# A change to a kernel

A Trainium2 kernel in raw Bass. Each change is traced through the code before it is run; then its result is given, and at the end why.

## The inputs

From the reference program:

~~~python
kernel_name = 'mk_prb_d1_jaxref_r4_d58d8e'
_drawn_inputs = setup_inputs
def setup_inputs(seed: int=0):
    np.random.seed(seed)
    _w = jnp.asarray
    def _L0_attn_setup():
        import jax, jax.numpy as jnp
        import numpy as np
        D_MODEL = 256
        N_HEADS = 16
        D_HEAD = D_MODEL // N_HEADS
        SEQ = 1024
        BATCH = 1
        key = jax.random.key(seed)
        kx, kq, kk, kv, ko = jax.random.split(key, 5)
        scale = (1.0 / D_MODEL) ** 0.5
        return {'x': jax.random.normal(kx, (BATCH, SEQ, D_MODEL), dtype=jnp.float32), 'W_Q': jax.random.normal(kq, (D_MODEL, D_MODEL), dtype=jnp.float32) * scale, 'W_K': jax.random.normal(kk, (D_MODEL, D_MODEL), dtype=jnp.float32) * scale, 'W_V': jax.random.normal(kv, (D_MODEL, D_MODEL), dtype=jnp.float32) * scale, 'W_o': jax.random.normal(ko, (D_MODEL, D_MODEL), dtype=jnp.float32) * scale}
    _L0_attn_in = _L0_attn_setup()
    def _L0_ffn_setup():
        import jax, jax.numpy as jnp
        import numpy as np
        E = 16
        F_C = 2.0
        D = 256
        I = 4 * D
        IS = 2 * D
        B, S = (4, 256)
        key = jax.random.key(seed)
        ks = jax.random.split(key, 8)
        w = 0.02
        return {'hidden_states': jax.random.normal(ks[0], (B, S, D), dtype=jnp.float32), 'gate_w': jax.random.normal(ks[1], (E, D), dtype=jnp.float32) * w, 'Wg': jax.random.normal(ks[2], (E, I, D), dtype=jnp.float32) * w, 'Wu': jax.random.normal(ks[3], (E, I, D), dtype=jnp.float32) * w, 'Wd': jax.random.normal(ks[4], (E, D, I), dtype=jnp.float32) * w, 'Sg': jax.random.normal(ks[5], (IS, D), dtype=jnp.float32) * w, 'Su': jax.random.normal(ks[6], (IS, D), dtype=jnp.float32) * w, 'Sd': jax.random.normal(ks[7], (D, IS), dtype=jnp.float32) * w}
    _L0_ffn_in = _L0_ffn_setup()
    _d = {'L0_attn_x': _L0_attn_in['x'], 'L0_attn_W_Q': _L0_attn_in['W_Q'], 'L0_attn_W_K': _L0_attn_in['W_K'], 'L0_attn_W_V': _L0_attn_in['W_V'], 'L0_attn_W_o': _L0_attn_in['W_o'], 'L0_ffn_gate_w': _L0_ffn_in['gate_w'], 'L0_ffn_Wg': _L0_ffn_in['Wg'], 'L0_ffn_Wu': _L0_ffn_in['Wu'], 'L0_ffn_Wd': _L0_ffn_in['Wd'], 'L0_ffn_Sg': _L0_ffn_in['Sg'], 'L0_ffn_Su': _L0_ffn_in['Su'], 'L0_ffn_Sd': _L0_ffn_in['Sd']}
    _x0 = _d['L0_attn_x']
    _d['L0_attn_x'] = jax.random.normal(jax.random.fold_in(jax.random.key(seed), 1), (1, 4096, 256), dtype=_x0.dtype)
    del _x0
    return _d
def setup_inputs(seed=0):
    import zlib
    import numpy as np
    out = dict(_drawn_inputs(seed))
    spreads = {}
    factors = {'L0_ffn_gate_w': 8.0,
     'L0_ffn_Wg': 8.0,
     'L0_ffn_Wu': 8.0,
     'L0_ffn_Wd': 8.0,
     'L0_attn_W_Q': 8.0,
     'L0_attn_W_K': 8.0,
     'L0_attn_W_V': 8.0,
     'L0_attn_W_o': 8.0,
     'L0_ffn_Sg': 8.0,
     'L0_ffn_Su': 8.0,
     'L0_ffn_Sd': 8.0}
    for name, (base, spread) in spreads.items():
        noise = np.random.default_rng([zlib.crc32(name.encode()), seed]).standard_normal(out[name].shape)
        drawn = base * np.exp(spread * noise) if base else spread * noise
        out[name] = jnp.asarray(drawn.astype(out[name].dtype))
    for name, factor in factors.items():
        out[name] = (out[name] * factor).astype(out[name].dtype)
    return out
~~~

## The kernel

This version passes the check below. Parts that the changes do not touch are left out, as marked.

~~~python
import concourse.bass as bass
from concourse import mybir
from contextlib import ExitStack
F32 = mybir.dt.float32
F32R = mybir.dt.float32r
BF16 = mybir.dt.bfloat16
I32 = mybir.dt.int32
U32 = mybir.dt.uint32
ACT = mybir.ActivationFunctionType
ALU = mybir.AluOpType
AX = mybir.AxisListType
P = 128
T = 4096
D = 256
DC = D // P
H = 16
DH = D // H
E = 16
CAP = 2 * T // E
IE = 4 * D
IS = 2 * D
NT = T // P
GT = 512
NG = T // GT
TG = GT // P
VW = 32
HG = 4
NHG = H // HG
TERMS = [(0, 0), (0, 1), (1, 0), (1, 1), (0, 2), (2, 0)]
KR = len(TERMS) * DH
KM = KR + 3
TW = D + E
NEG = -1e30
EPS = 1e-5
class Core:
    def __init__(self, nc, ctx):
        self.nc, self.ctx = nc, ctx
    def sb(self, name, shape, dt=F32):
        return self.ctx.enter_context(self.nc.sbuf_tensor(name, shape, dt))
    def bank(self, name, dt=F32, n=1):
        return self.ctx.enter_context(self.nc.psum_tensor(name, [P, 512 * n], dt))
    def sem(self, name):
        return self.ctx.enter_context(self.nc.semaphore(name))
class Chain:
    def __init__(self, eng, sem, per=0, i=0):
        self.eng, self.sem, self.n, self.first = eng, sem, 0, (i * per if per else 0)
        self.per = per
    def __call__(self, ins):
        self.n += 1
        ins.then_inc(self.sem, 1)
        self.eng.wait_ge(self.sem, self.first + self.n)
    def done(self):
        assert not self.per or self.n == self.per, self.n
def wait_alone(k, eng, sem, value):
    eng.wait_ge(sem, value)
    eng.sem_inc(k.s_alone[eng.engine], 1)
def constants(nc, k):
    k.identf = k.sb("identf", [P, P])
    k.identb = k.sb("identb", [P, P], BF16)
    k.before = k.sb("before", [P, P], BF16)
    k.onesf = k.sb("onesf", [P, P])
    k.onesb = k.sb("onesb", [P, P], BF16)
    k.maskqk = k.sb("maskqk", [P, P], BF16)
    k.maskkq = k.sb("maskkq", [P, P], BF16)
    s = k.sem("s_const")
    with nc.Block() as block:
        @block.gpsimd
        def _(eng):
            fills = [(k.identf, 0.0), (k.identb, 0.0), (k.onesf, 1.0), (k.onesb, 1.0), (k.before, 1.0),
                     (k.maskqk, 0.0), (k.maskkq, 0.0)]
            for buf, v in fills:
                eng.memset(buf[:, :], v).then_inc(s, 1)
            eng.wait_ge(s, len(fills))
            for buf, op, base, ch, st, fill in [
                (k.identf, ALU.not_equal, 0, 1, -1, 1.0),
                (k.identb, ALU.not_equal, 0, 1, -1, 1.0),
                (k.before, ALU.is_gt, 0, -1, 1, 0.0),
                (k.maskqk, ALU.is_ge, 0, 1, -1, NEG),
                (k.maskkq, ALU.is_ge, 0, -1, 1, NEG),
            ]:
                eng.affine_select(out=buf[:, :], in_=buf[:, :], pattern=[[st, P]], compare_op=op, fill=fill,
                                  base=base, channel_multiplier=ch).then_inc(s, 1)
def project(nc, k, x, wq, wk, wv, gate):
    ctx = ExitStack()
    c = Core(nc, ctx)
    with ctx:
        X = [c.sb(f"p_x{s}", [P, TG, D]) for s in range(2)]
        XN = [c.sb(f"p_xn{s}", [P, TG, D]) for s in range(2)]
        XS = [c.sb(f"p_xs{s}", [P, DC, GT]) for s in range(2)]
        WQK = c.sb("p_wqk", [P, 2, DC, D])
        WVG = c.sb("p_wvg", [P, DC, D + E])
        VP = [c.sb(f"p_v{s}", [P, TG, H, VW]) for s in range(2)]
        PTS = [c.sb(f"p_parts{s}", [P, 4, 3, GT], BF16) for s in range(2)]
        R = c.sb("p_rest", [P, 4, GT])
        ST = c.sb("p_st", [P, TG, 6])
        MV = c.sb("p_mv", [P, TG, 2])
        VE = c.sb("p_ve", [P, TG])
        SD = c.sb("p_sd", [P, TG])
        Y0 = c.sb("p_y0", [P, TG])
        Y1 = c.sb("p_y1", [P, TG])
        RS = c.sb("p_rs", [P, TG])
        pT = [c.bank(f"p_pt{n}") for n in range(2)]
        pV = [c.bank(f"p_pv{n}") for n in range(2)]
        pQ = [c.bank(f"p_pq{n}") for n in range(4)]
# ... lines 105 to 114 stand in the diff
        xg = x.rearrange("a (g k p) d -> (a g) p k d", k=TG, p=P)
        tabg = k.table.rearrange("(g k p) w -> g p k w", k=TG, p=P)
        vdg = k.vd.rearrange("(g k p) w -> g p k w", k=TG, p=P)
        with nc.Block() as block:
            @block.sync
            def _(eng):
                for s in range(2):
                    eng.dma_start(X[s][:, :, :], xg[s]).then_inc(s_x[s], 16)
                for n, w in enumerate((wq, wk)):
# ... lines 124 to 154 stand in the diff
            def _(eng):
                ch = Chain(eng, s_dve)
                for s in range(2):
                    ch(eng.memset(VP[s][:, :, :, :], 0.0))
                for s in range(2):
                    ch(eng.memset(VP[s][:, :, :, DH:DH + 1], 1.0))
                base = ch.n
                NORM = TG + 1 + 5
                def norm(i, s):
                    g = 2 * i + s
                    eng.wait_ge(s_x[s], 16 * i + 16)
                    for t in range(TG):
                        last = eng.bn_stats(ST[:, t, :], X[s][:, t, :])
                        last.then_inc(s_dve, 1)
                    first = base + g * NORM
                    wait_alone(k, eng, s_dve, first + TG)
                    for t in range(TG):
                        last = eng.bn_aggr(MV[:, t, :], ST[:, t, :])
                    last.then_inc(s_dve, 1)
                    eng.wait_ge(s_dve, first + TG + 1)
                    eng.tensor_scalar(VE[:, :], MV[:, :, 1], EPS, None, ALU.add).then_inc(s_ve, 1)
                    eng.wait_ge(s_sd, g + 1)
                    n = [first + TG + 1]
                    def link(ins):
                        n[0] += 1
                        ins.then_inc(s_dve, 1)
                        eng.wait_ge(s_dve, n[0])
                    link(eng.reciprocal(Y0[:, :], SD[:, :]))
                    link(eng.tensor_tensor(Y1[:, :], Y0[:, :], Y0[:, :], ALU.mult))
                    link(eng.tensor_tensor(Y1[:, :], Y1[:, :], VE[:, :], ALU.mult))
                    link(eng.tensor_scalar(Y1[:, :], Y1[:, :], -0.5, 1.5, ALU.mult, ALU.add))
                    link(eng.tensor_tensor(RS[:, :], Y0[:, :], Y1[:, :], ALU.mult))
                    for t in range(TG):
                        last = eng.tensor_scalar(XN[s][:, t, :], X[s][:, t, :], MV[:, t, 0:1], RS[:, t:t + 1],
# ... lines 189 to 195 stand in the diff
                        eng.wait_ge(s_v, 4 * g + t + 1)
                        ps = pV[t % 2]
                        eng.tensor_copy(k.SC[:, :, bass.ds(4 * g + t, 1)].rearrange("p e o -> p (e o)"),
# ... lines 199 to 204 stand in the diff
                        eng.scalar_tensor_tensor(out=R[:, m, :], in0=pQ[m][:, :], scalar=0.25 if m < 2 else 1.0,
                                                 in1=PTS[s][:, m, 0, :], op0=ALU.mult,
                                                 op1=ALU.subtract).then_inc(s_r, 1)
                for s in range(2):
                    eng.sem_inc(s_vst[s], 16)
                norm(0, 0)
                norm(0, 1)
# ... lines 212 to 223 stand in the diff
                    eng.sem_inc(s_pst[s], 64)
# ... lines 225 to 237 stand in the diff
                        eng.wait_ge(s_qk, 4 * g + m + 1)
                        eng.mul(PTS[s][:, m, 0, :], pQ[m][:, :], 0.25 if m < 2 else 1.0).then_inc(s_hi, 1)
                    for m in range(4):
                        eng.wait_ge(s_r, 4 * g + m + 1 + 4)
# ... lines 242 to 252 stand in the diff
                def group(i, s):
                    g = 2 * i + s
                    for m in range(4):
                        eng.wait_ge(s_mid, 4 * g + m + 1)
                        eng.tensor_tensor(PTS[s][:, m, 2, :], R[:, m, :], PTS[s][:, m, 1, :],
                                          ALU.subtract).then_inc(s_lo, 1)
                with eng.Fori(0, NG // 2) as i:
                    for s in range(2):
# ... lines 261 to 293 stand in the diff
        k.TH = k.sb("r_th", [P, E], I32)
        k.BIT = k.sb("r_bit", [P, E], I32)
        k.CAND = k.sb("r_cand", [P, E], I32)
        k.GE = k.sb("r_ge", [P, E, NT], BF16)
        k.CN = k.sb("r_cn", [P, E])
        k.MK = k.sb("r_mk", [P, E], I32)
        k.RUN = k.sb("r_run", [P, E, NT])
        k.IOTA = k.sb("r_iota", [P, 32])
        k.PCOL = k.sb("r_pcol", [P, 1])
        k.TROW = k.sb("r_trow", [P, NT])
        k.ZB = k.sb("r_zb", [P, 512], BF16)
        k.s_cn = k.sem("r_scn")
        k.s_bis = k.sem("r_bis")
        self.MX = k.sb("r_mx", [P, NT])
        self.ST = k.sb("r_st", [P, NT, E])
        self.s_d, self.s_lg, self.s_exp, self.s_dq, self.s_st, self.s_io = (
            k.sem(f"r_{n}") for n in ("d", "lg", "exp", "dq", "sst", "io"))
    def gpsimd(self, eng):
        k = self.k
        eng.iota(k.IOTA[:, :], [[1, 32]], base=0, channel_multiplier=0, allow_small_or_imprecise_dtypes=True)
        eng.iota(k.PCOL[:, :], [[1, 1]], base=0, channel_multiplier=1, allow_small_or_imprecise_dtypes=True)
        eng.iota(k.TROW[:, :], [[P, NT]], base=0, channel_multiplier=0, allow_small_or_imprecise_dtypes=True)
        eng.memset(k.ZB[:, :], 0.0)
        eng.memset(k.RUN[:, :, :], 1.0).then_inc(self.s_io, 1)
        eng.wait_ge(self.s_io, 1)
        eng.memset(k.RUN[:, :, 0:1], 0.0)
    def scalar(self, eng):
        eng.wait_ge(self.s_lg, 1)
        eng.activation(self.k.SC[:, :, :], self.k.SC[:, :, :], ACT.Exp).then_inc(self.s_exp, 1)
    def sync(self, eng):
        eng.wait_ge(self.s_st, 1)
        eng.dma_start(self.k.table.rearrange("(t p) w -> p t w", p=P)[:, :, D:TW],
                      self.ST[:, :, :]).then_inc(self.s_dq, 16)
    def vector(self, eng):
        k, MX, ST, SC = self.k, self.MX, self.ST, self.k.SC
        ch = Chain(eng, self.s_d)
        by_t = SC[:, :, :].rearrange("p e t -> p t e")
        wide = MX[:, None, :].to_broadcast([P, E, NT])
        ch(eng.tensor_reduce(MX[:, :], by_t, AX.X, ALU.max))
        eng.tensor_tensor(SC[:, :, :], SC[:, :, :], wide, ALU.subtract).then_inc(self.s_lg, 1)
        eng.wait_ge(self.s_exp, 1)
        ch(eng.tensor_reduce(MX[:, :], by_t, AX.X, ALU.add))
        ch(eng.reciprocal(MX[:, :], MX[:, :]))
        ch(eng.tensor_tensor(SC[:, :, :], SC[:, :, :], wide, ALU.mult))
        eng.tensor_copy(ST[:, :, :], by_t).then_inc(self.s_st, 1)
        ch(eng.memset(k.TH[:, :], 0))
        ch(eng.memset(k.BIT[:, :], 1 << 30))
        count(eng, k, ch)
def count(eng, k, step):
    step(eng.tensor_tensor(k.CAND[:, :], k.TH[:, :], k.BIT[:, :], ALU.bitwise_or))
    step(eng.tensor_tensor(k.GE[:, :, :], k.SC[:, :, :],
                           k.CAND[:, :, None].bitcast(F32).to_broadcast([P, E, NT]), ALU.is_ge))
    eng.tensor_reduce(k.CN[:, :], k.GE[:, :, :], AX.X, ALU.add).then_inc(k.s_cn, 1)
    step(eng.tensor_scalar(k.BIT[:, :], k.BIT[:, :], 1, None, ALU.logical_shift_right))
class Lists:
    def __init__(self, c, k):
        self.k = k
        self.ABV = c.sb("l_abv", [P, E, NT], BF16)
        self.EQU = c.sb("l_equ", [P, E, NT], BF16)
        self.N = c.sb("l_n", [P, E])
        self.SA = c.sb("l_sa", [P, E, NT])
        self.SE = c.sb("l_se", [P, E, NT])
        self.SLI = c.sb("l_sli", [P, E, NT], I32)
        self.HII = c.sb("l_hii", [P, E, NT], I32)
        self.LOI = c.sb("l_loi", [P, E, NT], I32)
        self.HI = c.sb("l_hi", [P, E, NT])
        self.LO = c.sb("l_lo", [P, E, NT])
        self.OHI = [c.sb(f"l_ohi{s}", [P, E, 2, 16], BF16) for s in range(2)]
        self.ONE = [c.sb(f"l_one{s}", [P, E, 16], BF16) for s in range(2)]
        self.OLO = [c.sb(f"l_olo{s}", [P, E, 32], BF16) for s in range(2)]
        self.IDF = c.sb("l_idf", [P, 512])
        self.IDU = c.sb("l_idu", [16, E * 32], U32)
        self.s_d, self.s_msk, self.s_pre, self.s_slot, self.s_one, self.s_oh, self.s_ohf = (
            c.sem(f"l_{n}") for n in ("d", "msk", "pre", "slot", "sone", "oh", "ohf"))
        self.s_acc, self.s_idf, self.s_fin, self.s_ids, self.s_dq = (
            c.sem(f"l_{n}") for n in ("acc", "sidf", "fin", "ids", "dq"))
    def slots_dve(self, eng, banks):
        k, flat = self.k, lambda b: b[:, :, :].rearrange("p e t -> p (e t)")
        ch = Chain(eng, self.s_d)
        th = k.TH[:, :, None].bitcast(F32).to_broadcast([P, E, NT])
# ... lines 374 to 391 left out
        eng.sem_inc(self.s_slot, 1)
        eng.sem_inc(self.s_ohf, 2)
# ... lines 394 to 401 left out
    def rows_dve(self, eng, t, s):
        k = self.k
        eng.wait_ge(self.s_ohf, t + 1)
        eng.tensor_tensor(self.ONE[s][:, :, :], k.IOTA[:, None, 0:16].to_broadcast([P, E, 16]),
                          self.HI[:, :, bass.ds(t, 1)].to_broadcast([P, E, 16]), ALU.is_equal).then_inc(self.s_one, 1)
        eng.tensor_tensor(self.OLO[s][:, :, :], k.IOTA[:, None, :].to_broadcast([P, E, 32]),
                          self.LO[:, :, bass.ds(t, 1)].to_broadcast([P, E, 32]), ALU.is_equal)
        eng.wait_ge(self.s_one, t + 1)
        eng.tensor_scalar(self.OHI[s][:, :, 0, :], self.ONE[s][:, :, :], k.PCOL[:, 0:1], None, ALU.mult)
        eng.tensor_scalar(self.OHI[s][:, :, 1, :], self.ONE[s][:, :, :], k.TROW[:, bass.ds(t, 1)], None,
# ... lines 412 to 420 left out
    def finish_pe(self, eng, acc, out):
# ... lines 422 to 426 left out
        for f in range(4):
            for a in range(2):
                col = 32 * f + 16 * a
                last = eng.matmul(out[0:16, f * P:(f + 1) * P], k.identf[:, col:col + 16],
# ... lines 431 to 443 left out
def attend(nc, k):
    ctx = ExitStack()
    c = Core(nc, ctx)
    NQ = T // GT
# ... lines 448 to 452 left out
    with ctx:
        KT = c.sb("a_k", [KM, HG, T], BF16)
        QT = [c.sb(f"a_q{n}", [KM, HG, GT], BF16) for n in range(5)]
        V = c.sb("a_v", [P, NKB, HG * VW])
        PR = [c.sb(f"a_p{n}", [P, HG, GT]) for n in range(2)]
# ... lines 458 to 461 left out
        OT = [c.sb(f"a_ot{n}", [P, GT]) for n in range(2)]
# ... lines 463 to 486 left out
        def weight(u):
            if u[0] == "unit":
                return (GT if u[4] < u[1] else (u[3] + 1) * P) + 64
            return {"max": 1200, "out": 1000, "bit": 2000}[u[0]]
        def plan():
# ... lines 492 to 496 left out
            width = [GT - max(0, b - NB * j) * P for j in range(NQ) for b in range(BLOCKS[j])]
# ... lines 498 to 524 left out
        def fetch_q(eng, g, j):
            for n, (tq, _) in enumerate(TERMS):
                eng.dma_start(QT[SLOT[j]][n * DH:(n + 1) * DH, :, :],
                              qv[0, tq, :, bass.ds(g * HG, HG), j * GT:(j + 1) * GT]).then_inc(s_q[SLOT[j]], 16)
        def fetch_kv(eng, g, n):
            for m, (_, tk) in enumerate(TERMS):
                eng.dma_start(KT[m * DH:(m + 1) * DH, :, n * GT:(n + 1) * GT],
                              qv[1, tk, :, bass.ds(g * HG, HG), n * GT:(n + 1) * GT]).then_inc(s_kv[n], 16)
            eng.dma_start(V[:, n * NB:(n + 1) * NB, :],
                          vv[:, n * NB:(n + 1) * NB, bass.ds(g * HG * VW, HG * VW)]).then_inc(s_kv[n], 16)
        KV = 16 * (len(TERMS) + 1)
        QS = 16 * len(TERMS)
        def store_rows(eng, g, j):
            wait_alone(k, eng, s_mf, g * PER + F + USES.index(("out", j)) + 1 + 3)
            eng.dma_start(av[:, j * NB:(j + 1) * NB, bass.ds(g * HG * DH, HG * DH)],
# ... lines 540 to 548 left out
        with nc.Block() as block:
            @block.sync
            def _(eng):
# ... lines 552 to 558 left out
                for n in range(2):
                    eng.sem_inc(s_as[n], 16)
                with eng.Fori(0, NHG) as g:
# ... lines 562 to 593 left out
            def _(eng):
                def use(g, n, u):
                    ps = pM[n % 3]
                    eng.wait_ge(s_mb, (g * PER + F if g is not None else 0) + n + 1)
                    if u[0] == "unit":
                        _, j, h, r, kc = u
                        w = GT if kc < j else (r + 1) * P
                        eng.tensor_reduce(MP[j % 2][:, h * NB + r, kc:kc + 1], ps[:, 0:w], AX.X,
# ... lines 602 to 628 left out
                def rows(g, n, u):
                    if u[0] == "unit" and u[1:] == (u[1],) + units(u[1])[-1]:
                        j = u[1]
                        eng.wait_ge(s_mf, (g * PER + F if g is not None else 0) + n + 1 + 3)
                        eng.tensor_reduce(NM[j % 2][:, :], MP[j % 2][:, :, 0:j + 1], AX.X, ALU.max,
                                          negate=True).then_inc(s_nm, 1)
                soft.vector(eng)
                for n, u in enumerate(FIRST):
                    use(None, n, u)
                    rows(None, n, u)
                with eng.Fori(0, NHG) as g:
                    for n, u in enumerate(USES):
                        use(g, n, u)
                        rows(g, n, u)
            @block.scalar
            def _(eng):
                soft.scalar(eng)
                with eng.Fori(0, NHG) as g:
                    n = 0
                    for j in range(NQ):
                        for b in range(NB * (j + 1)):
                            off = max(0, b - NB * j) * P
                            for a in range(2):
                                eng.wait_ge(s_st, g * 2 * ALL + 2 * n + a + 1)
                                eng.wait_ge(s_pv, g * ALL + n + 1)
                                eng.activation(PR[b % 2][:, 2 * a:2 * a + 2, off:GT],
                                               pS[a][:, :].rearrange("p (h n) -> p h n", h=2)[:, :, off:GT],
# ... lines 656 to 658 left out
                        eng.copy(OT[j % 2][:, :], pO[:, :]).then_inc(s_ev, 1)
            @block.tensor
            def _(eng):
                def use(g, n, u):
# ... lines 663 to 669 left out
                    if u[0] == "unit":
                        _, j, h, r, kc = u
                        w = GT if kc < j else (r + 1) * P
                        q = QT[SLOT[j]][0:KR, h, r * P:(r + 1) * P]
                        last = eng.matmul(ps[:, 0:w], q, KT[0:KR, h, kc * GT:kc * GT + w], start=True, stop=kc < j)
# ... lines 675 to 679 left out
                    elif u[0] == "max":
                        eng.wait_ge(s_nm, turned(g, u[1]) + 1)
                        last = eng.transpose(ps[0:HG * NB, 0:P], NM[u[1] % 2][:, :], k.identf[:, :])
                    else:
                        eng.wait_ge(s_ev, g * NQ + u[1] + 2)
                        for r in range(NB):
                            last = eng.transpose(ps[:, r * P:(r + 1) * P], OT[u[1] % 2][:, r * P:(r + 1) * P],
                                                 k.identf[:, :])
# ... lines 688 to 691 left out
                eng.sem_inc(s_mf, 3)
                eng.sem_inc(s_pv, 2)
                eng.sem_inc(s_ex, 2)
                eng.sem_inc(s_ev, 1)
# ... lines 696 to 698 left out
                with eng.Fori(0, NHG) as g:
                    n = [0]
                    blk = 0
                    def scores(j, b, blk, a):
                        off = max(0, b - NB * j) * P
                        eng.wait_ge(s_ex, g * 2 * ALL + 2 * blk + a - 2 + 1 + 2)
                        for h in (2 * a, 2 * a + 1):
                            col = (h % 2) * GT
                            last = eng.matmul(pS[a][:, col + off:col + GT], KT[0:KM, h, b * P:(b + 1) * P],
                                              QT[SLOT[j]][0:KM, h, off:GT], start=True, stop=b < NB * j)
# ... lines 709 to 712 left out
                    def product(j, b, blk):
# ... lines 714 to 717 left out
                        for h in range(HG):
                            last = eng.matmul(pO[h * VW:(h + 1) * VW, off:GT], V[:, b, h * VW:(h + 1) * VW],
                                              PR[b % 2][:, h, off:GT], start=b == 0, stop=b == NB * j + NB - 1,
# ... lines 721 to 741 left out
class Network:
    def __init__(self, c, name, IC):
        self.IC = IC
        self.G = [c.sb(f"{name}_g{s}", [P, GT]) for s in range(2)]
        self.HT = [c.sb(f"{name}_h{s}", [P, IC, GT]) for s in range(2)]
# ... lines 747 to 751 left out
    def act(self, eng, n, before=lambda ic: None):
# ... lines 753 to 757 left out
    def dve(self, eng, n, s, beside=lambda ic: None):
# ... lines 759 to 763 left out
    def up(self, eng, n, ic, wg, wu, rhs):
        eng.wait_ge(self.s_h, n * self.IC + ic + 1)
        for ps, w in ((self.pG, wg), (self.pU, wu)):
            for d in range(DC):
                last = eng.matmul(ps[ic % 2][:, :], w(d, ic), rhs(d), start=d == 0, stop=d == DC - 1)
        last.then_inc(self.s_gu, 1)
    def rows(self, eng, lhs, rhs, first=False, last=False):
        for t in range(TG):
            ins = eng.matmul(self.pO[t // 2][:, (t % 2) * D:(t % 2 + 1) * D], lhs(t), rhs,
                             start=first and t % 2 == 0, stop=last, skip_group_check=True)
        return ins
    def down(self, eng, n, s, ic, wd, first, last):
        eng.wait_ge(self.s_h, n * self.IC + ic + 1 + 2)
        ins = self.rows(eng, lambda t: self.HT[s][:, ic, t * P:(t + 1) * P], wd(ic), first, last)
        if last:
            ins.then_inc(self.s_o, 1)
def mix(nc, k, x, wo, sg, su, sd, out):
# ... lines 781 to 783 left out
    with ctx:
        net = Network(c, "m", IC)
        WG = c.sb("m_wg", [P, DC, IS])
        WU = c.sb("m_wu", [P, DC, IS])
        WD = c.sb("m_wd", [P, IC, D])
        WO = c.sb("m_wo", [P, DC, D])
        X = [c.sb(f"m_x{s}", [P, TG, D]) for s in range(2)]
        A = [c.sb(f"m_a{s}", [P, TG, D]) for s in range(2)]
        AT = [c.sb(f"m_at{s}", [P, DC, GT]) for s in range(2)]
        O = [c.sb(f"m_o{s}", [P, TG, D]) for s in range(2)]
        pT = c.bank("m_pt")
# ... lines 795 to 801 left out
        xg = x.rearrange("a (g k p) d -> (a g) p k d", k=TG, p=P)
        og = out.rearrange("a (g k p) d -> (a g) p k d", k=TG, p=P)
        ag = k.attn.rearrange("(g k p) d -> g p k d", k=TG, p=P)
        with nc.Block() as block:
            @block.sync
            def _(eng):
                def fetch(g, s):
                    eng.dma_start(A[s][:, :, :], ag[g]).then_inc(s_in[s], 16)
                    eng.dma_start(X[s][:, :, :], xg[g]).then_inc(s_in[s], 16)
# ... lines 811 to 814 left out
                for s in range(2):
                    eng.sem_inc(s_out[s], 16)
# ... lines 817 to 819 left out
                with eng.Fori(0, NG // 2 - 1) as i:
# ... lines 821 to 823 left out
                for s in range(2):
                    store(NG // 2 - 1, s)
                lists.finish_sync(eng)
                for s in range(2):
                    eng.wait_ge(s_out[s], 16 * (NG // 2 + 1))
            @block.scalar
            def _(eng):
                with eng.Fori(0, NG // 2) as i:
                    for s in range(2):
                        g = 2 * i + s
                        def rows(d):
                            if d < DC:
                                eng.wait_ge(s_t, DC * g + d + 1)
                                eng.copy(AT[s][:, d, :], pT[:, :]).then_inc(s_at, 1)
                        net.act(eng, g, rows)
            @block.vector
            def _(eng):
                lists.slots_dve(eng, sums)
                with eng.Fori(0, NG // 2) as i:
                    for s in range(2):
# ... lines 844 to 848 left out
                        for t in range(TG):
                            eng.tensor_tensor(O[s][:, t, :], X[s][:, t, :],
                                              net.pO[t // 2][:, (t % 2) * D:(t % 2 + 1) * D],
                                              ALU.add).then_inc(net.s_oe, 1)
                lists.finish_dve(eng, pI, pT)
            @block.tensor
            def _(eng):
                eng.sem_inc(net.s_h, 2)
                eng.sem_inc(net.s_oe, TG)
                eng.sem_inc(s_at, 1)
                lists.slots_pe(eng, sums, pI)
                eng.wait_ge(s_w, 64)
                with eng.Fori(0, NG // 2) as i:
                    for s in range(2):
                        g = 2 * i + s
                        rhs = lambda d: k.XT[:, d, bass.ds(g * GT, GT)]
# ... lines 865 to 867 left out
                        for d in range(DC):
                            eng.wait_ge(s_at, DC * g + d + 1)
                            for t in range(TG):
                                last = eng.transpose(pT[:, t * P:(t + 1) * P], A[s][:, t, d * P:(d + 1) * P],
                                                     k.identf[:, :])
                            last.then_inc(s_t, 1)
                            net.up(eng, g, d, wg, wu, rhs)
                        eng.wait_ge(s_at, DC * (g + 1) + 1)
                        eng.wait_ge(net.s_oe, TG * g + TG)
                        for d in range(DC):
                            net.rows(eng, lambda t: AT[s][:, d, t * P:(t + 1) * P], WO[:, d, :], first=d == 0)
# ... lines 879 to 883 left out
                lists.finish_pe(eng, pI, pT)
def experts(nc, k, wg, wu, wd, out):
# ... lines 886 to 891 left out
    with ctx:
        WGU = [c.sb(f"e_wgu{s}", [P, 2, DC, IE]) for s in range(2)]
        WD = [c.sb(f"e_wd{s}", [P, IC, D]) for s in range(2)]
        WGUP = c.sb("e_wgup", [P, IC, 2, 2 * DC, P], F32R)
        WDP = c.sb("e_wdp", [P, IC, 2, D], F32R)
        XG = [[c.sb(f"e_x{s}{t}", [P, TW]) for t in range(TG)] for s in range(2)]
        XT = [c.sb(f"e_xt{s}", [P, DC, 2, GT], F32R) for s in range(2)]
        G = [c.sb(f"e_g{n}", [P, GT]) for n in range(2)]
        HF = [c.sb(f"e_hf{n}", [P, GT]) for n in range(2)]
        HP = [c.sb(f"e_hp{n}", [P, 2, GT], F32R) for n in range(4)]
        W4 = [c.sb(f"e_w{s}", [P, TG]) for s in range(2)]
        Y = [[c.sb(f"e_y{s}{t}", [P, D]) for t in range(TG)] for s in range(2)]
        IG = [c.sb(f"e_ig{s}", [P, TG], U32) for s in range(2)]
        IY = [c.sb(f"e_iy{s}", [P, TG], U32) for s in range(2)]
        pT = [c.bank(f"e_pt{n}") for n in range(DC)]
# ... lines 907 to 918 left out
        rows = out.rearrange("a t d -> (a t) d")
# ... lines 920 to 924 left out
        def ahead(i, s, ic):
# ... lines 926 to 928 left out
        with nc.Block() as block:
            @block.sync
            def _(eng):
# ... lines 932 to 941 left out
                with eng.Fori(0, E // 2) as i:
# ... lines 943 to 955 left out
            def _(eng):
                def gather(i, s):
                    wait_alone(k, eng, s_ig[s], 16 * i + 16)
                    for t in range(TG):
                        eng.indirect_dma_start(out=XG[s][t][:, :], out_offset=None, in_=k.table[:, :],
                                               in_offset=bass.IndirectOffsetOnAxis(ap=IG[s][:, t:t + 1], axis=0)
# ... lines 962 to 964 left out
                with eng.Fori(0, E // 2) as i:
                    for s in range(2):
# ... lines 967 to 972 left out
                        for t in range(TG):
                            eng.indirect_dma_start(out=rows, out_offset=bass.IndirectOffsetOnAxis(
# ... lines 975 to 977 left out
                        eng.sem_inc(s_add, 1)
# ... lines 979 to 981 left out
            def _(eng):
                def high_gate_up(i, s, ic):
# ... lines 984 to 987 left out
                    eng.copy(WGUP[:, ic, HIGH, :, :], gate_up(s, ic)).then_inc(s_guh, 1)
                def high_down(i, s, ic):
                    eng.copy(WDP[:, ic, HIGH, :], WD[s][:, ic, :]).then_inc(s_dh, 1)
                def tokens(e, s, d):
                    if d == 0:
                        eng.wait_ge(s_t, e + 1)
                    eng.copy(XT[s][:, d, HIGH, :], pT[d][:, :]).then_inc(s_xh, 1)
# ... lines 995 to 997 left out
                for d in range(DC):
                    tokens(0, 0, d)
                with eng.Fori(0, E // 2) as i:
                    for s in range(2):
                        e = 2 * i + s
                        for ic in range(IC):
# ... lines 1004 to 1007 left out
                            high_gate_up(*ahead(i, s, ic))
                            eng.wait_ge(s_h, m + 1 + 2)
                            eng.copy(HP[ic % 4][:, HIGH, :], HF[ic % 2][:, :]).then_inc(s_hh, 1)
                            high_down(*ahead(i, s, ic))
                            if ic == IC - 2:
                                for d in range(DC):
                                    tokens(e + 1, 1 - s, d)
            @block.vector
            def _(eng):
# ... lines 1017 to 1026 left out
                def tokens(e, s):
                    for d in range(DC):
                        eng.wait_ge(s_xh, DC * e + d + 1)
                        eng.tensor_tensor(XT[s][:, d, LOW, :], pT[d][:, :], XT[s][:, d, HIGH, :].bitcast(F32),
# ... lines 1031 to 1035 left out
                with eng.Fori(0, E // 2) as i:
                    for s in range(2):
                        e = 2 * i + s
                        eng.wait_ge(s_g[s], 64 * i + 64)
                        for t in range(TG):
                            last = eng.tensor_copy(W4[s][:, t:t + 1], XG[s][t][:, bass.ds(e + D, 1)])
                        last.then_inc(s_w4, 1)
                        for ic in range(IC):
# ... lines 1044 to 1047 left out
                            low_gate_up(*ahead(i, s, ic))
# ... lines 1049 to 1051 left out
                            low_down(*ahead(i, s, ic))
# ... lines 1053 to 1057 left out
                        for t in range(TG):
                            eng.tensor_scalar(Y[s][t][:, :], pO[t // 2][:, (t % 2) * D:(t % 2 + 1) * D],
                                              W4[s][:, t:t + 1], None, ALU.mult).then_inc(s_oe, 1)
            @block.tensor
            def _(eng):
                def turn(i, e, s):
                    eng.wait_ge(s_g[s], 64 * i + 64)
                    eng.wait_ge(s_xl, DC * e + DC)
                    for d in range(DC):
                        for t in range(TG):
                            last = eng.transpose(pT[d][:, t * P:(t + 1) * P], XG[s][t][:, d * P:(d + 1) * P],
                                                 k.identf[:, :])
                    last.then_inc(s_t, 1)
                def up(i, s, ic):
# ... lines 1072 to 1074 left out
                    for w, ps in enumerate((pG, pU)):
                        for n, (d, (a, b)) in enumerate((d, ab) for d in range(DC) for ab in PAIRS):
                            last = eng.matmul(ps[ic % 2][:, :], WGUP[:, ic, a, w * DC + d, :], XT[s][:, d, b, :],
                                              start=n == 0, stop=n == DC * len(PAIRS) - 1)
                    last.then_inc(s_gu, 1)
                def down(i, s, ic):
# ... lines 1081 to 1083 left out
                    for t in range(TG):
                        for n, (a, b) in enumerate(PAIRS):
                            last = eng.matmul(pO[t // 2][:, (t % 2) * D:(t % 2 + 1) * D],
# ... lines 1087 to 1090 left out
                eng.sem_inc(s_h, 2)
                eng.sem_inc(s_oe, TG)
                eng.sem_inc(s_xl, DC)
                eng.sem_inc(s_add, 2)
                eng.sem_inc(s_dn, IC)
                turn(0, 0, 0)
                with eng.Fori(0, E // 2) as i:
                    for s in range(2):
                        e = 2 * i + s
                        eng.wait_ge(s_xl, DC * (e + 1) + DC)
# ... lines 1101 to 1103 left out
                        for ic in range(IC):
                            if ic + 2 < IC:
                                up(i, s, ic + 2)
                            if ic == IC - 4:
                                turn(i + s, e + 1, 1 - s)
                            down(i, s, ic)
def program(nc, x, wq, wk, wv, wo, gate, wg, wu, wd, sg, su, sd, out):
    with ExitStack() as ctx:
        k = Core(nc, ctx)
        k.table = nc.dram_tensor("gather_table", (T, TW), F32, kind="Internal").ap()
        k.qkd = nc.dram_tensor("qk_parts", (2, 3, D, T), BF16, kind="Internal").ap()
        k.vd = nc.dram_tensor("v_padded", (T, H * VW), F32, kind="Internal").ap()
        k.attn = nc.dram_tensor("attention", (T, D), F32, kind="Internal").ap()
# ... lines 1117 to 1120 left out
        with ExitStack() as inner:
            k.ctx = inner
            k.XT = k.sb("xn_t", [P, DC, T])
# ... lines 1124 to 1129 left out
def kernel(**inputs):
# ... lines 1131 to 1152 left out
    out = nc.dram_tensor("out", (1, T, D), F32, kind="ExternalOutput").ap()
# ... lines 1154 to 1156 left out
~~~

## The check

Each version is built for the chip and then run in the instruction-level simulator with its race detector on. The run must end, and the outputs must be finite and agree with the reference within bounds. A version can fail by a data race, a semaphore race, a deadlock, NaN or inf, wrong values, a read of memory that it has not written, or a refusal by the build. The simulator fills memory that was never written with NaN and refuses most reads of bytes that still belong to an earlier tile.

## Change 1, to the kernel above

~~~diff
--- before.py
+++ after.py
@@ -105,10 +105,9 @@
         s_w = c.sem("p_w")
         s_x = [c.sem(f"p_sx{s}") for s in range(2)]
         s_ve, s_sd, s_xn, s_dve = (c.sem(f"p_{n}") for n in ("ve", "sd", "xn_", "dve"))
-        s_tab = c.sem("p_tab")
-        s_tr, s_xs, s_qk, s_v, s_vev = (c.sem(f"p_{n}") for n in ("tr", "xs", "qk", "v", "vev"))
+        s_tab = [c.sem(f"p_tab{s}") for s in range(2)]
+        s_tr, s_xs, s_xt, s_qk, s_v, s_vev = (c.sem(f"p_{n}") for n in ("tr", "xs", "sxt", "qk", "v", "vev"))
         s_hi, s_r, s_mid, s_lo = (c.sem(f"p_{n}") for n in ("hi", "r", "mid", "lo"))
-        s_xt = [c.sem(f"p_xt{s}") for s in range(2)]
         s_vst = [c.sem(f"p_vst{s}") for s in range(2)]
         s_pst = [c.sem(f"p_pst{s}") for s in range(2)]
         s_vp = c.sem("p_vp")
@@ -124,31 +123,34 @@
                     eng.dma_start(WQK[:, n, :, :], w.rearrange("(c p) n -> p c n", p=P)).then_inc(s_w, 16)
                 eng.dma_start(WVG[:, :, 0:D], wv.rearrange("(c p) n -> p c n", p=P)).then_inc(s_w, 16)
                 eng.dma_start(WVG[:, :, D:D + E], gate.rearrange("(c p) n -> p c n", p=P)).then_inc(s_w, 16)
-                for s in range(2):
-                    eng.sem_inc(s_xt[s], 16)
-                def group(i, s, load):
+                def load(g, s):
+                    wait_alone(k, eng, s_xn, g - 1)
+                    eng.dma_start(X[s][:, :, :], xg[g]).then_inc(s_x[s], 16)
+                def table(g, s):
+                    wait_alone(k, eng, s_xn, g + 1)
+                    eng.dma_start(tabg[g][:, :, 0:D], XN[s][:, :, :]).then_inc(s_tab[s], 16)
+                def group(i, s, loads, tables):
                     g = 2 * i + s
-                    if load:
-                        wait_alone(k, eng, s_xn, g + 1)
-                        eng.dma_start(X[s][:, :, :], xg[g + 2]).then_inc(s_x[s], 16)
-                    wait_alone(k, eng, s_xn, g + 1)
-                    eng.dma_start(tabg[g][:, :, 0:D], XN[s][:, :, :]).then_inc(s_tab, 16)
-                    wait_alone(k, eng, s_xs, 2 * (g + 1) + 2)
-                    eng.dma_start(k.XT[:, :, bass.ds(g * GT, GT)], XS[s][:, :, :]).then_inc(s_xt[s], 16)
                     wait_alone(k, eng, s_vev, 4 * (g + 1) + 2)
                     eng.dma_start(vdg[g], VP[s][:, :, :, :].rearrange("p k h w -> p k (h w)")).then_inc(s_vst[s], 16)
+                    if loads:
+                        load(g + 3, 1 - s)
+                    if tables:
+                        table(g + 2, s)
                     for m in range(4):
                         wait_alone(k, eng, s_lo, 4 * g + m + 1 + 4)
                         eng.dma_start(k.qkd[m // 2, :, (m % 2) * P:(m % 2 + 1) * P, bass.ds(g * GT, GT)]
                                       .rearrange("t r n -> r t n"), PTS[s][:, m, :, :]).then_inc(s_pst[s], 16)
-                with eng.Fori(0, NG // 2 - 1) as i:
-                    for s in range(2):
-                        group(i, s, True)
-                for s in range(2):
-                    group(NG // 2 - 1, s, False)
-                eng.wait_ge(s_tab, 16 * NG)
-                for s in range(2):
-                    eng.wait_ge(s_xt[s], 16 * (NG // 2) + 16)
+                table(0, 0)
+                load(2, 0)
+                table(1, 1)
+                with eng.Fori(0, NG // 2 - 2) as i:
+                    for s in range(2):
+                        group(i, s, True, True)
+                for n in range(NG - 4, NG):
+                    group(n // 2, n % 2, n + 3 < NG, n + 2 < NG)
+                for s in range(2):
+                    eng.wait_ge(s_tab[s], 16 * (NG // 2))
                     eng.wait_ge(s_pst[s], 64 * (NG // 2) + 64)
                     eng.wait_ge(s_vst[s], 16 * (NG // 2) + 16)
             @block.vector
@@ -189,7 +191,7 @@
                                                  ALU.subtract, ALU.mult)
                         if t == TG - 1:
                             last.then_inc(s_xn, 1)
-                def evacuate(i, s):
+                def values(i, s):
                     g = 2 * i + s
                     eng.wait_ge(s_vst[s], 16 * i + 16)
                     for t in range(TG):
@@ -199,6 +201,8 @@
                                         ps[:, D:D + E])
                         eng.tensor_copy(VP[s][:, t, :, 0:DH],
                                         ps[:, 0:D].rearrange("p (h d) -> p h d", h=H)).then_inc(s_vev, 1)
+                def rest(i, s):
+                    g = 2 * i + s
                     for m in range(4):
                         eng.wait_ge(s_hi, 4 * g + m + 1)
                         eng.wait_ge(s_lo, 4 * g + m + 1)
@@ -212,12 +216,14 @@
                 with eng.Fori(0, NG // 2 - 1) as i:
                     for s in range(2):
                         g = 2 * i + s
+                        values(i, s)
                         eng.wait_ge(s_tr, g + 1)
-                        eng.wait_ge(s_tab, 16 * g + 16)
+                        eng.wait_ge(s_tab[s], 16 * i + 16)
                         norm(i + 1, s)
-                        evacuate(i, s)
-                for s in range(2):
-                    evacuate(NG // 2 - 1, s)
+                        rest(i, s)
+                for s in range(2):
+                    values(NG // 2 - 1, s)
+                    rest(NG // 2 - 1, s)
             @block.scalar
             def _(eng):
                 for s in range(2):
@@ -225,13 +231,17 @@
                 def root(g):
                     eng.wait_ge(s_ve, g + 1)
                     eng.activation(SD[:, :], VE[:, :], ACT.Sqrt).then_inc(s_sd, 1)
-                def group(i, s, ahead):
-                    g = 2 * i + s
+                def rows(g, s):
                     eng.wait_ge(s_tr, g + 1)
-                    eng.wait_ge(s_xt[s], 16 * i + 16)
                     for d in range(DC):
                         eng.copy(XS[s][:, d, :], pT[d][:, :]).then_inc(s_xs, 1)
+                    for d in range(DC):
+                        eng.copy(k.XT[:, d, bass.ds(g * GT, GT)], pT[d][:, :]).then_inc(s_xt, 1)
+                def group(i, s, ahead, roots):
+                    g = 2 * i + s
                     if ahead:
+                        rows(g + 1, 1 - s)
+                    if roots:
                         root(g + 2)
                     eng.wait_ge(s_pst[s], 64 * i + 64)
                     for m in range(4):
@@ -242,11 +252,12 @@
                         eng.copy(PTS[s][:, m, 1, :], R[:, m, :]).then_inc(s_mid, 1)
                 root(0)
                 root(1)
+                rows(0, 0)
                 with eng.Fori(0, NG // 2 - 1) as i:
                     for s in range(2):
-                        group(i, s, True)
-                for s in range(2):
-                    group(NG // 2 - 1, s, False)
+                        group(i, s, True, True)
+                for s in range(2):
+                    group(NG // 2 - 1, s, s == 0, False)
             @block.gpsimd
             def _(eng):
                 eng.sem_inc(s_lo, 4)
@@ -261,33 +272,41 @@
                         group(i, s)
             @block.tensor
             def _(eng):
-                eng.sem_inc(s_xs, 2)
+                eng.sem_inc(s_xt, 2)
                 eng.sem_inc(s_vev, 2)
                 eng.sem_inc(s_r, 4)
+                def turn(g, s):
+                    eng.wait_ge(s_xn, g + 1)
+                    eng.wait_ge(s_xt, 2 * g + 2)
+                    for d in range(DC):
+                        for t in range(TG):
+                            last = eng.transpose(pT[d][:, t * P:(t + 1) * P], XN[s][:, t, d * P:(d + 1) * P],
+                                                 k.identf[:, :])
+                    last.then_inc(s_tr, 1)
+                def group(i, s, ahead):
+                    g = 2 * i + s
+                    eng.wait_ge(s_xs, 2 * (g + 1))
+                    for t in range(TG):
+                        eng.wait_ge(s_vev, 4 * g + t + 1)
+                        for d in range(DC):
+                            last = eng.matmul(pV[t % 2][:, 0:D + E], XS[s][:, d, t * P:(t + 1) * P],
+                                              WVG[:, d, :], start=d == 0, stop=d == DC - 1)
+                        last.then_inc(s_v, 1)
+                    if ahead:
+                        turn(g + 1, 1 - s)
+                    for m in range(4):
+                        eng.wait_ge(s_r, 4 * g + m + 1)
+                        for d in range(DC):
+                            last = eng.matmul(pQ[m][:, :], WQK[:, m // 2, d, (m % 2) * P:(m % 2 + 1) * P],
+                                              XS[s][:, d, :], start=d == 0, stop=d == DC - 1)
+                        last.then_inc(s_qk, 1)
+                turn(0, 0)
                 eng.wait_ge(s_w, 64)
-                with eng.Fori(0, NG // 2) as i:
-                    for s in range(2):
-                        g = 2 * i + s
-                        eng.wait_ge(s_xn, g + 1)
-                        eng.wait_ge(s_xs, 2 * g + 2)
-                        for d in range(DC):
-                            for t in range(TG):
-                                last = eng.transpose(pT[d][:, t * P:(t + 1) * P], XN[s][:, t, d * P:(d + 1) * P],
-                                                     k.identf[:, :])
-                        last.then_inc(s_tr, 1)
-                        eng.wait_ge(s_xs, 2 * (g + 1) + 2)
-                        for t in range(TG):
-                            eng.wait_ge(s_vev, 4 * g + t + 1)
-                            for d in range(DC):
-                                last = eng.matmul(pV[t % 2][:, 0:D + E], XS[s][:, d, t * P:(t + 1) * P],
-                                                  WVG[:, d, :], start=d == 0, stop=d == DC - 1)
-                            last.then_inc(s_v, 1)
-                        for m in range(4):
-                            eng.wait_ge(s_r, 4 * g + m + 1)
-                            for d in range(DC):
-                                last = eng.matmul(pQ[m][:, :], WQK[:, m // 2, d, (m % 2) * P:(m % 2 + 1) * P],
-                                                  XS[s][:, d, :], start=d == 0, stop=d == DC - 1)
-                            last.then_inc(s_qk, 1)
+                with eng.Fori(0, NG // 2 - 1) as i:
+                    for s in range(2):
+                        group(i, s, True)
+                for s in range(2):
+                    group(NG // 2 - 1, s, s == 0)
 class Scores:
     def __init__(self, k):
         self.k = k
~~~

### Trace

1. The diff, in order:
- Semaphores: `s_tab` becomes two, and `s_xt` becomes one.
- Sync: `load`, `table` and `group` are rescheduled. The DMA of XS to `k.XT` is gone. Touched: X, XN, VP, PTS, `s_x`, `s_tab`, `s_vst`, `s_pst`.
- Vector: `evacuate` is split into `values` (pV, SC, VP) before `norm` and `rest` (pQ, R) after it. The table wait is per slot.
- Scalar: `rows(g+1)` copies pT to XS and to `k.XT`, one group ahead.
- Tensor: `turn` (pT) runs one group ahead, between the V and QK products. `s_xt` starts at 2, and `s_xs` no longer starts at 2.

2. Ranges, with NG = 8. Sync runs table 0, load 2, table 1. Its loop has 2 trips, g = 0..3, giving loads 3..6 and tables 2..5. The tail n = 4..7 gives load 7 at n=4 and tables 6, 7 at n=4, 5. Loads 0 and 1 come from the prologue. Each group has one load and one table, and each `s_tab[s]` ends at 4*16 = 64, equal to the final wait. Scalar runs rows 0, then loop g = 0..5 gives rows 1..6 and roots 2..7, and the tail gives rows 7. Tensor runs turn 0, then 1..6, then 7. All ranges close.

3. Can load g overwrite X while norm g-2 reads it? `load` waits `s_xn` >= g-1, the increment on the last `tensor_scalar` of norm g-2. For g=3 that is 2, for g=7 it is 6. Same-slot loads share `s_x[s]`, but load g comes after norm g-2, which waited for the full count of load g-2. No two are in flight on one semaphore.

4. XN. norm g+2 waits `s_tr` >= g+1 (turn g) and `s_tab[s]` >= 16i+16. At g=0 the latter is 16, table 0; at g=5 (i=2, s=1) it is 48, tables 1, 3, 5. `table(g+2, s)` is issued only once `s_xn` >= g+3, after norm g+2, which had waited for the previous table. The slot counts cannot mix, and XN is free when rewritten.

5. pT. `turn(g)` waits `s_xt` >= 2g+2. With 2 from the start, turn 0 needs 2, turn 1 needs 4 (both XT copies of rows 0), turn 7 needs 16 (2 + 14, rows 0..6). Do the XS copies, which also read pT, finish first? They precede the XT copies on ScalarE, whose queue is strict FIFO according to the Trainium skill's PSUM page. The scalar reads start only after `s_tr` >= g+1. PE writes and ACT reads of these banks never overlap.

6. Could the initial `sem_inc(s_xt, 2)` be confused with scalar increments? The first scalar increment follows `s_tr` >= 1, which follows turn 0, which comes after the initial increment and its wait. `s_xs` is raised only by scalar: V of g waits 2(g+1), so 2 at g=0 and 16 at g=7, exactly rows 0..g. The missing initial 2 matches the removed +2.

7. XS. rows(g+1) writes XS[1-s], last read by V and QK of g-1. It waits `s_tr` >= g+2. The transpose carrying that increment is issued after V(g), itself after QK(g-1). The Trainium skill's TensorE page states that matmuls complete in program order, and a transpose is a matmul. At g=1, rows 2 writes XS[0] after turn 2, which follows QK(0). XS[s] for QK(g) is not touched by rows(g+1). Closed.

8. `k.XT` used to be filled by DMA and is now filled by ScalarE. The output is fp32 [P, GT] in SBUF with a dynamic start, and the source is fp32 PSUM, both allowed for this engine. Rows 0..7 cover columns 0..4095 in both chunks. Readers are in `mix`, in a later Block, and the values are those the DMA carried. Dropping the DMA wait removes nothing needed, since no DMA writes XT now. Vector already writes `k.SC` with a dynamic offset; nothing printed forbids it for `copy`.

9. VP. values(g) waits `s_vst[s]` >= 16i+16, the initial 16 plus stores up to g-2. The store of g waits `s_vev` >= 4(g+1)+2, hence all four copies. The final wait is 80 = 16 + 64. pV[t%2] for V(g, t) waits 4g+t+1 with 2 from the start, so copy 4g+t-2 is done. At g=1, t=0 that is 5, three copies, numbers 0..2, and number 2 was the last on bank 0. The order holds.

10. R, PTS and pQ. rest(g) waits `s_hi` and `s_lo` 4g+m+1 as before. The QK product waits `s_r`, with 4 from the start: QK(g, m) follows rest(g-1, m), which followed the scalar high copy through `s_hi`. PTS rewriting waits `s_pst[s]` >= 64i+64, full multiples of four DMAs. `rest` defines its own `g`, and the printed part uses no name left behind in `values`.

11. Deadlock, first trips. Vector finishes norms 0 and 1, with roots 0 and 1 on scalar. PE turn 0, then scalar rows 0 gives `s_xs` 2, and V(0) proceeds with values(0). PE runs turn 1 (`s_xn` 2, `s_xt` 4). Scalar rows 1 runs, then root(2) waits `s_ve` 3. Vector has `s_tr` 1, table 0 and load 2, all issued before sync's group 0, so norm 2 sends `s_ve` 3 and receives `s_sd` 3. PE's QK(0) needs only the initial `s_r`. Scalar high, vector rest, scalar mid and gpsimd low follow.

12. Sync in that trip: the VP store (`s_vev` 6), load 3 (`s_xn` 2), table 2 (`s_xn` 3, met by norm 2), then PTS stores after rest 0. Does norm 3 need something behind a blocked sync entry? It needs table 1 and load 3, both ahead. In general norm g+2 needs load g+2, issued in sync group g-1 before table g+1, which waits only norm g+1. Table g+2 blocks on norm g+2, which needs nothing later from sync. PTS stores of g-1 need rest(g-1), which precedes values(g).

13. Last trips. Sync n=4: load 7 after norm 5, then table 6 after norm 6. Vector at g=5 needs load 7 and table 5, both available. Vector tail: values 6 needs V(6), PE has XS from rows 6, turn 7 needs `s_xt` 16. Scalar's rows 7 then goes on to the high copies of 6. PE group 7 has no turn left, and its wait for `s_xs` 16 is met by rows 7. No cycle appears.

14. Norm scratch: SD is rewritten by root(g+2) only after `s_ve` g+3, issued by vector after norm g+1's reads in its queue. VE is rewritten only after that engine waited `s_sd` for the former root. The `s_dve` count stays base + 10g, as `values` and `rest` add none in printed lines. Semaphore total is unchanged at three for these names, and no buffer grows.

15. Weighing: no fault found. The riskiest new access is rows(g+1) overwriting XS[1-s] after QK(g-1) has read it; `eng.wait_ge(s_tr, g + 1)` inside `rows`, with the transpose issued behind those matmuls, closes it. The remaining doubt is the builder's handling of ScalarE's dynamic output. The forecast is a pass.

Verdict before the run: it passes the check (chance of passing: 88 in 100).

### Result

The version passed the check.

## Why change 1 passed

A near version was refused by the build:

~~~text
AssertionError: a register-held lhsT / LDWEIGHTS address is not supported with float32 operands
  line 1142, in program: project(nc, k, x, wq, wk, wv, gate)
  line 270, in project: @block.tensor
  line 304, in _: group(i, s, True)
  line 289, in group: last = eng.matmul(pV[t % 2][:, 0:D + E], k.XT[:, d, bass.ds(g * GT + t * P, P)],
~~~

From that version to this one (the hunks that bear on the fault; 6 others are left out):

~~~diff
--- before.py
+++ after.py
@@ -87,4 +87,5 @@
         X = [c.sb(f"p_x{s}", [P, TG, D]) for s in range(2)]
         XN = [c.sb(f"p_xn{s}", [P, TG, D]) for s in range(2)]
+        XS = [c.sb(f"p_xs{s}", [P, DC, GT]) for s in range(2)]
         WQK = c.sb("p_wqk", [P, 2, DC, D])
         WVG = c.sb("p_wvg", [P, DC, D + E])
@@ -231,12 +232,14 @@
                     eng.wait_ge(s_ve, g + 1)
                     eng.activation(SD[:, :], VE[:, :], ACT.Sqrt).then_inc(s_sd, 1)
-                def rows(g):
+                def rows(g, s):
                     eng.wait_ge(s_tr, g + 1)
                     for d in range(DC):
-                        eng.copy(k.XT[:, d, bass.ds(g * GT, GT)], pT[d][:, :]).then_inc(s_xs, 1)
+                        eng.copy(XS[s][:, d, :], pT[d][:, :]).then_inc(s_xs, 1)
+                    for d in range(DC):
+                        eng.copy(k.XT[:, d, bass.ds(g * GT, GT)], pT[d][:, :]).then_inc(s_xt, 1)
                 def group(i, s, ahead, roots):
                     g = 2 * i + s
                     if ahead:
-                        rows(g + 1)
+                        rows(g + 1, 1 - s)
                     if roots:
                         root(g + 2)
@@ -270,10 +273,10 @@
             @block.tensor
             def _(eng):
-                eng.sem_inc(s_xs, 2)
+                eng.sem_inc(s_xt, 2)
                 eng.sem_inc(s_vev, 2)
                 eng.sem_inc(s_r, 4)
                 def turn(g, s):
                     eng.wait_ge(s_xn, g + 1)
-                    eng.wait_ge(s_xs, 2 * g + 2)
+                    eng.wait_ge(s_xt, 2 * g + 2)
                     for d in range(DC):
                         for t in range(TG):
@@ -283,9 +286,9 @@
                 def group(i, s, ahead):
                     g = 2 * i + s
-                    eng.wait_ge(s_xs, 2 * (g + 1) + 2)
+                    eng.wait_ge(s_xs, 2 * (g + 1))
                     for t in range(TG):
                         eng.wait_ge(s_vev, 4 * g + t + 1)
                         for d in range(DC):
-                            last = eng.matmul(pV[t % 2][:, 0:D + E], k.XT[:, d, bass.ds(g * GT + t * P, P)],
+                            last = eng.matmul(pV[t % 2][:, 0:D + E], XS[s][:, d, t * P:(t + 1) * P],
                                               WVG[:, d, :], start=d == 0, stop=d == DC - 1)
                         last.then_inc(s_v, 1)
~~~

The easiest place to break is the stationary operand of the V product. This version feeds it from a static slice: `eng.matmul(pV[t % 2][:, 0:D + E], XS[s][:, d, t * P:(t + 1) * P],` where `s`, `d` and `t` are Python numbers. The near version used `k.XT[:, d, bass.ds(g * GT + t * P, P)]`, float32 and indexed through the `Fori` variable. The build refused it: "a register-held lhsT / LDWEIGHTS address is not supported with float32 operands". That rule comes from the message.

Keeping `XS` means a copy of pT into `XS[s]` before the one into `k.XT`, and its reuse needs an order. `rows(g + 1, 1 - s)` overwrites the slot that the products of group g-1 read. Its `eng.wait_ge(s_tr, g + 1)`, with g+1 passed in, asks for g+2, and the transposes carrying that increment are issued after those products. The TensorE page says matmuls start and complete in program order. `turn` waits `s_xt`, whose increments come from the later copies out of pT, so pT is free by then. The simulator passed this version; a chip run is not run.

The trace in hindsight. The forecast was right. Step 7 decided the new hazard, the reuse of `XS`: for g = 1, rows 2 waits `s_tr` 3, behind QK(0). The counts in steps 5 and 9 recount correctly: 2 + 14 = 16 for turn 7, and 16 + 64 = 80 for the VP stores. The trace never asked whether the stationary operand of the V product may be addressed by a register, which is what the near version failed on; it tested dynamic addressing only for ScalarE's write. Step 8 left the dynamic ScalarE output resting on "nothing printed forbids it", and the result settles that the builder accepts it.

To carry over. When a change moves matmul operands between a staging buffer and a buffer indexed by a `Fori` variable, check that every float32 lhsT keeps a static address, and that the staging slot's rewrite waits on an increment that proves its last matmul read complete, such as that of the read itself or of a matmul or transpose issued after it.
